# A change to a kernel

A Trainium2 kernel in raw Bass. Each change is traced through the code before it is run; then its result is given, and at the end why.

## The inputs

From the reference program:

~~~python
kernel_name = 'mk_hybrid_d2_jaxref_r8_eb51c3'
~~~

The reference program's inputs, by name, type and shape:

~~~text
L0_attn_a_x: float32 [4, 1024, 128]
L0_attn_a_Wq: float32 [128, 128]
L0_attn_a_Wk: float32 [128, 128]
L0_attn_a_Wv: float32 [128, 128]
L0_attn_b_Wq: float32 [128, 128]
L0_attn_b_Wk: float32 [128, 128]
L0_attn_b_Wv: float32 [128, 128]
L0_attn_b_Wff: float32 [128, 128]
L0_attn_b_bff: float32 [128]
L0_ffn_router_prob: float32 [4, 256, 4]
L0_ffn_norm_w: float32 [128]
L0_ffn_norm_b: float32 [128]
L0_ffn_q_w: float32 [128, 128]
L0_ffn_q_b: float32 [128]
L0_ffn_k_w: float32 [128, 128]
L0_ffn_k_b: float32 [128]
L0_ffn_v_w: float32 [128, 128]
L0_ffn_v_b: float32 [128]
L0_ffn_o_w: float32 [128, 128]
L0_ffn_o_b: float32 [128]
L1_attn_a_Wq: float32 [128, 1024]
L1_attn_a_bq: float32 [1024]
L1_attn_a_Wk: float32 [128, 1024]
L1_attn_a_bk: float32 [1024]
L1_attn_a_Wv: float32 [128, 1024]
L1_attn_a_bv: float32 [1024]
L1_attn_a_Wproj: float32 [1024, 128]
L1_attn_a_bproj: float32 [128]
L1_attn_a_wq_feat: float32 [64, 32]
L1_attn_a_wk_feat: float32 [64, 32]
L1_attn_b_Wq: float32 [128, 128]
L1_attn_b_Wk: float32 [128, 128]
L1_attn_b_Wv: float32 [128, 128]
L1_attn_b_Wg1: float32 [128, 16]
L1_attn_b_Wg2: float32 [16, 128]
L1_attn_b_bg2: float32 [128]
L1_attn_b_Wg: float32 [128, 128]
L1_attn_b_g_norm_w: float32 [8]
L1_attn_b_Wo: float32 [128, 128]
L1_ffn_router_ln_scale: float32 [128]
L1_ffn_router_ln_bias: float32 [128]
L1_ffn_router_w: float32 [8, 128]
L1_ffn_router_b: float32 [8]
L1_ffn_expert_ln_scale: float32 [8, 128]
L1_ffn_expert_ln_bias: float32 [8, 128]
L1_ffn_w1: float32 [8, 512, 128]
L1_ffn_b1: float32 [8, 512]
L1_ffn_w2: float32 [8, 128, 512]
L1_ffn_b2: float32 [8, 128]
~~~

## The kernel

This version passes the check below. Parts that the changes do not touch are left out, as marked.

~~~python
from contextlib import ExitStack
import concourse.bass as bass
from concourse import mybir
F32 = mybir.dt.float32
F32R = mybir.dt.float32r
BF16 = mybir.dt.bfloat16
ALU = mybir.AluOpType
ACT = mybir.ActivationFunctionType
AX = mybir.AxisListType.X
P = 128
D = 128
B = 4
T = 1024
TILES = T // P
NT = B * TILES
BANK = 512
MASKED = -1.0e30
LN_EPS = 1e-5
class Core:
    def __init__(self, nc, ctx):
        self.nc, self.ctx = nc, ctx
        self.x = ctx.enter_context(nc.sbuf_tensor("x_resident", [P, NT, D], F32))
        self.ident = ctx.enter_context(nc.sbuf_tensor("ident", [P, P], F32))
        self.ident_bf = ctx.enter_context(nc.sbuf_tensor("ident_bf", [P, P], BF16))
        self.minus_half = ctx.enter_context(nc.sbuf_tensor("minus_half", [P, 2 * TILES], F32))
        self.one = ctx.enter_context(nc.sbuf_tensor("one", [P, 1], F32))
        self.bank = ctx.enter_context(nc.psum_tensor("banks", [P, 8, BANK], F32))
        self.passed = nc.alloc_semaphore(name="passed")
        self.stage = ""
    def sem(self, name):
        return self.nc.alloc_semaphore(name=f"{self.stage}_{name}")
    def sbuf(self, stage_ctx, name, shape, dtype=F32):
        return stage_ctx.enter_context(self.nc.sbuf_tensor(f"{self.stage}_{name}", shape, dtype))
def wait_past(engine, semaphore, value):
    if not (isinstance(value, int) and value <= 0):
        engine.wait_ge(semaphore, value)
def wait_apart(core, engine, semaphore, value):
    engine.wait_ge(semaphore, value)
    engine.sem_inc(core.passed, 1)
def tile_at(x, tile):
    return x[:, bass.ds(tile, 1), :].rearrange("p o d -> p (o d)")
def load_stage(core, x_dram):
    nc = core.nc
    core.stage = "load"
# ... lines 45 to 66 left out
    core.stage = "store"
# ... lines 68 to 75 left out
class LayerNorm:
    STEPS = 2 * TILES
    def __init__(self, core, ctx, name="ln"):
        self.core = core
        self.stats = core.sbuf(ctx, f"{name}_stats", [P, TILES, 6])
        self.moments = core.sbuf(ctx, f"{name}_moments", [P, TILES, 2])
        self.rstd = core.sbuf(ctx, f"{name}_rstd", [P, TILES])
        self.padded = core.sbuf(ctx, f"{name}_padded", [P, TILES])
        self.steps = core.sem(f"{name}_steps")
        self.padded_ready = core.sem(f"{name}_padded_ready")
        self.scaled = core.sem(f"{name}_scaled")
    def moments_of(self, dve, it):
        before = it * self.STEPS
        for i in range(TILES):
            dve.bn_stats(self.stats[:, i, :], tile_at(self.core.x, it * TILES + i)).then_inc(self.steps, 1)
        wait_apart(self.core, dve, self.steps, before + TILES)
        for i in range(TILES):
            dve.bn_aggr(self.moments[:, i, :], self.stats[:, i, :]).then_inc(self.steps, 1)
    def rstd_of(self, pool, it):
        wait_apart(self.core, pool, self.steps, (it + 1) * self.STEPS)
        pool.tensor_scalar(self.padded[:], self.moments[:, :, 1], LN_EPS, None, ALU.add).then_inc(self.padded_ready, 1)
        pool.wait_ge(self.padded_ready, it + 1)
        pool.tensor_tensor(self.rstd[:], self.padded[:], self.core.minus_half[:, 0:TILES], ALU.pow).then_inc(self.scaled, 1)
def causal_stage(core, wq_t, wk_t, wv_t):
    nc, x, bank = core.nc, core.x, core.bank
    core.stage = "causal"
    scale = float(D) ** -0.5
    s_ = core.sem
    w_in, mask_made = s_("w_in"), s_("mask_made")
    normed, turned, ht_copied, projected, qkv_copied = (
        s_("normed"), s_("turned"), s_("ht_copied"), s_("projected"), s_("qkv_copied"))
    scored, masked, maxed, shifted, probs = s_("scored"), s_("masked"), s_("maxed"), s_("shifted"), s_("probs")
    p_turned, pt_copied, mixed, inverted, added = (
        s_("p_turned"), s_("pt_copied"), s_("mixed"), s_("inverted"), s_("added"))
    chunks = T // BANK
    groups = [(qt, g) for qt in range(TILES) for g in range(qt // 4 + 1)]
    NG = len(groups)
    with ExitStack() as ctx:
        sb = lambda name, shape, dtype=F32: core.sbuf(ctx, name, shape, dtype)
        ln = LayerNorm(core, ctx)
        wq, wk, wv = sb("wq", [P, D]), sb("wk", [P, D]), sb("wv", [P, D])
        above = sb("above", [P, P])
        h = sb("h", [P, TILES, D])
        h_t = sb("h_t", [P, T])
        q_t, k_t, v = sb("q_t", [P, T]), sb("k_t", [P, T]), sb("v", [P, TILES, D])
        top, shift, total, inverse = (sb("top", [P, TILES]), sb("shift", [P, TILES]), sb("total", [P, TILES]),
                                      sb("inverse", [P, TILES]))
# ... lines 123 to 140 left out
                def normalise(it):
                    dve.wait_ge(ln.scaled, it + 1)
                    wait_past(dve, turned, it * chunks)
                    for i in range(TILES):
                        dve.tensor_scalar(h[:, i, :], tile_at(x, it * TILES + i), ln.moments[:, i, 0:1],
                                          ln.rstd[:, i:i + 1], ALU.subtract, ALU.mult).then_inc(normed, 1)
# ... lines 147 to 276 left out
class Heads:
    GROUP = 4
    SLOTS = 3
    def __init__(self, core, ctx, name, heads, kind):
        nc = core.nc
        self.core, self.name, self.heads, self.kind = core, name, heads, kind
        self.width = D // heads
        self.groups = heads // self.GROUP
        self.total = B * self.groups
        self.pairs = [2, 1] if kind == F32R else [3, 2, 1]
        self.parts = len(self.pairs)
        self.rows = sum(self.pairs) * self.width
        self.span = min(n for n in (32, 64, 128) if n >= self.rows + 2)
        self.per_tile = min(2, P // self.span)
        self.slabs = self.GROUP // self.per_tile
        self.gw = self.GROUP * self.width
        shape = [self.total, self.slabs, self.per_tile, self.parts, self.width, T]
        dram_kind = F32 if kind == F32R else kind
        self.q_parts = nc.dram_tensor(f"{name}_q_parts", shape, dram_kind, kind="Internal").ap()
# ... lines 296 to 307 stand in the diff
    def rows_of(self, j, extra=0):
        base = j % self.per_tile * self.span
        return slice(base, base + self.rows + extra), j // self.per_tile
    def load(self, sp, n):
        k = n % self.SLOTS
        for h in range(self.per_tile):
            at = h * self.span
            for a, count in enumerate(self.pairs):
                end = at + count * self.width
                src = self.k_parts[n, :, h, 0:count].rearrange("s c e t -> (c e) s t")
                sp.dma_start(self.plain(self.k_stack[at:end, k]), src).then_inc(self.qk_in[k], 16)
                src = self.q_parts[n, :, h, a].rearrange("s e t -> e s t")
                for c in range(count):
                    rows = slice(at + c * self.width, at + (c + 1) * self.width)
                    sp.dma_start(self.plain(self.q_stack[rows, k]), src).then_inc(self.qk_in[k], 16)
                at = end
def experts(masked, lo, hi):
    if not masked:
        return [(lo, hi, D)]
    return [(2 * e, 2 * e + 2, D >> e) for e in range(lo // 2, hi // 2)]
def project_stage(core, hd, w, masked):
# ... lines 329 to 358 stand in the diff
                for tile, source in ((wq, w["q"]), (wk, w["k"]), (wv, w["v"])):
                    sp.dma_start(tile[:], source).then_inc(w_in, 16)
                sp.dma_start(out_bias[:], w["out_bias"].partition_broadcast(P)).then_inc(w_in, 16)
                if masked:
                    sp.dma_start(v_bias[:], w["v_bias"].partition_broadcast(P)).then_inc(w_in, 16)
                    for tile, source in ((q_bias, "q_bias"), (k_bias, "k_bias"), (norm_w, "norm_w"),
# ... lines 365 to 462 stand in the diff
                                vb = v_bias[:, g * hd.gw:(g + 1) * hd.gw].rearrange("p (j e) -> p j e", e=hd.width)
                                vb = vb.unsqueeze(1).broadcast_to([P, 4, hd.GROUP, hd.width])
# ... lines 465 to 543 stand in the diff
    s_ = core.sem
    G, W, T2 = hd.GROUP, hd.width, T // 2
    scale = float(D) ** -0.5
    LOADS, SLOTS, qk_in = hd.LOADS, hd.SLOTS, hd.qk_in
    q_stack, k_stack = hd.q_stack, hd.k_stack
# ... lines 549 to 551 left out
    shifted, probs, mixed, mix_copied, mix_turned, inverted, written = (
# ... lines 553 to 565 left out
    with ExitStack() as ctx:
        sb = lambda name, shape, dtype=F32: core.sbuf(ctx, name, shape, dtype)
# ... lines 568 to 574 left out
        with nc.Block() as block:
            @block.sync
            def _(sp):
                def shift_load(u):
                    qc = u % 2
                    sp.wait_ge(shift_copied, u + 1)
                    for part in range(2):
                        for h in range(hd.per_tile):
                            row = h * hd.span + hd.rows + part
# ... lines 584 to 590 stand in the diff
                    if u >= 2 and u % 2 == 0 and u // 2 + 2 < hd.total:
                        sp.wait_ge(shifted, u * ITEMS)
                        hd.load(sp, u // 2 + 2)
            @block.vector
            def _(dve):
# ... lines 596 to 600 left out
                def shifts(u):
# ... lines 602 to 605 left out
                    dve.tensor_scalar(shift[:, :, 0, :], top[:], -1.0, None, ALU.mult).then_inc(high_made, 1)
                    dve.wait_ge(high_made, u + 1)
                    dve.scalar_tensor_tensor(shift[:, :, 1, :], top[:], -1.0, shift[:, :, 0, :], ALU.mult,
                                             ALU.subtract).then_inc(shifts_made, 1)
                def write_mixed(u, at):
                    rows = bank[:, at, :].rearrange("p (i j r) -> p i j r", i=4, j=G)
                    dve.wait_ge(mix_turned, u + 1)
# ... lines 613 to 619 stand in the diff
                    maximum(0, m)
                shifts(0)
                for m in range(PAIRS // 2):
                    maximum(1, m)
# ... lines 624 to 635 left out
            def _(act):
                def exponential(u, kt, j):
                    n = 4 * kt + j
                    act.wait_ge(shifted, u * ITEMS + (n + 1))
                    if j == 0:
                        wait_past(act, mixed, u * TILES + (kt - 3))
                    act.activation(p[:, kt % 4, j, :], bank[:, ST + n % RING, :], ACT.Exp,
                                   scale=scale).then_inc(probs, 1)
                def copy_shifts(u):
                    act.wait_ge(shift_turned, u + 1)
                    wait_past(act, shift_in, (u - 1) * SHIFT_LOADS)
                    act.activation(shift_rows[:, u % 2, :], bank[0:8, special_place(u - 1) + 1, :],
                                   ACT.Copy).then_inc(shift_copied, 1)
                def copy_mix(u):
                    act.wait_ge(mixed, (u + 1) * TILES)
# ... lines 651 to 657 stand in the diff
                            exponential(u, kt, j)
                            if kt == 0 and j == 3 and u:
                                copy_mix(u - 1)
                            if kt == 5 and j == 1 and u + 1 < UNITS:
# ... lines 662 to 664 left out
            def _(pe):
# ... lines 666 to 706 left out
                def mix_values(u, kt, c):
# ... lines 708 to 711 left out
                    cols = slice(c * P * 2, (c + 1) * P * 2)
# ... lines 713 to 756 left out
def turns(engine, count, turn):
    turn(0, True, False)
    with engine.Fori(1, count - 1) as it:
        turn(it, False, False)
    turn(count - 1, False, True)
def output_stage(core, hd, masked):
    nc, x, bank = core.nc, core.x, core.bank
# ... lines 764 to 813 stand in the diff
        project_stage(core, hd, w, masked)
        attend_stage(core, hd)
        output_stage(core, hd, masked)
class Front:
    def __init__(self, core, ctx, second_eps=None, spare=0):
        self.core, self.second_eps = core, second_eps
        self.ln = LayerNorm(core, ctx)
        self.h = core.sbuf(ctx, "h", [P, TILES, D + spare])
        self.h_t = core.sbuf(ctx, "h_t", [P, T])
        self.normed, self.turned, self.copied = core.sem("normed"), core.sem("turned"), core.sem("ht_copied")
        if second_eps is not None:
            self.second, self.both = core.sbuf(ctx, "second", [P, TILES]), core.sbuf(ctx, "both", [P, TILES])
            self.small = core.sem("small")
# ... lines 827 to 829 left out
    def normalise(self, dve, it):
        ln = self.ln
        if self.second_eps is None:
            dve.wait_ge(ln.scaled, it + 1)
            rstd = ln.rstd
        else:
            dve.wait_ge(self.small, (it + 1) * 5)
            rstd = self.both
        dve.wait_ge(self.turned, it * 2)
        for i in range(TILES):
            dve.tensor_scalar(self.h[:, i, 0:D], tile_at(self.core.x, it * TILES + i), ln.moments[:, i, 0:1],
                              rstd[:, i:i + 1], ALU.subtract, ALU.mult).then_inc(self.normed, 1)
    def on_gpsimd(self, pool, it):
        ln = self.ln
# ... lines 844 to 846 left out
        second, small, base = self.second, self.small, it * 5
# ... lines 848 to 871 left out
def kernel_attention_stage(core, w):
    nc, x, bank = core.nc, core.x, core.bank
    core.stage = "lin"
    s_ = core.sem
    H, DH, F, HT = 16, 64, 32, 4
    w_in, filled, made = s_("w_in"), s_("filled"), s_("made")
    prepared, prep_copied = s_("prepared"), s_("prep_copied")
    featured, q_ready, biased, k_ready = s_("featured"), s_("q_ready"), s_("biased"), s_("k_ready")
# ... lines 880 to 883 left out
    projected, added, residual, tiles_added = s_("projected"), s_("added"), s_("residual"), s_("tiles_added")
    with ExitStack() as ctx:
        sb = lambda name, shape, dtype=F32: core.sbuf(ctx, name, shape, dtype)
        front = Front(core, ctx, spare=1)
        wq, wk, wv, wo = (sb(n, [DH, H, D]) for n in ("wq", "wk", "wv", "wo"))
        fq, fk = sb("fq", [DH, F]), sb("fk", [DH, F])
        bq, bk, bv = sb("bq", [DH, H]), sb("bk", [DH, H]), sb("bv", [DH, H])
        out_bias = sb("out_bias", [P, D])
# ... lines 892 to 895 left out
        ones = sb("ones", [P, 1])
# ... lines 897 to 924 left out
                def turn(it, first, last):
                    if not last:
                        front.on_gpsimd(pool, it + 1)
                    pool.wait_ge(front.normed, (it + 1) * TILES)
                    for i in range(TILES):
                        row = tile_at(x, it * TILES + i)
                        pool.tensor_tensor(row, row, out_bias[:], ALU.add).then_inc(residual, 1)
# ... lines 932 to 1004 left out
                def turn(it, first, last):
                    wait_past(act, projected, it * 2)
                    for n in range(8):
                        t, c = n // 2, n % 2
                        act.wait_ge(featured, it * 16 + (n + 1))
                        act.activation(q_f[:, t, c * BANK:(c + 1) * BANK], bank[:, 2 + n % 2, :], ACT.Exp,
                                       bias=bias_q[:, t:t + 1]).then_inc(q_ready, 1)
                    for i in range(TILES):
                        act.wait_ge(biased, it * TILES + (i + 1))
                        act.activation(k_f[:, i, :], k_raw[:, i % 2, :], ACT.Exp).then_inc(k_ready, 1)
                    if not last:
                        front.on_scalar(act, it + 1)
# ... lines 1017 to 1110 left out
class Mixture:
    GROUPS, PER = 4, EXPERTS // 4
    def __init__(self, core, ctx, name):
        nc = core.nc
        self.core, self.name = core, name
        core.stage = name
        sb = lambda n, shape, dtype=F32: core.sbuf(ctx, n, shape, dtype)
        self.w1 = [sb(f"w1_{part}", [P, EXPERTS, HIDDEN], F32R) for part in ("high", "low")]
        self.w2 = [sb(f"w2_{part}", [P, EXPERTS * HC, D], F32R) for part in ("high", "low")]
        self.raw_w1 = sb("raw_w1", [P, EXPERTS, HIDDEN])
        self.b1, self.raw_b1 = sb("b1_folded", [P, EXPERTS * HC]), sb("raw_b1", [P, EXPERTS * HC])
        self.scale, self.shift, self.b2 = sb("scale", [P, EXPERTS]), sb("shift", [P, EXPERTS]), sb("b2", [P, EXPERTS])
        self.x_parts = [sb(f"x_{part}", [P, T], F32R) for part in ("high0", "low0", "high1", "low1")]
        self.gates_t = nc.dram_tensor(f"{name}_gates_t", [EXPERTS, B * T], F32, kind="Internal").ap()
def mixture_layer(core, name, w):
    nc, x, bank = core.nc, core.x, core.bank
    E = EXPERTS
    CHUNKS, STEPS, LAG, RING, GATES = B * T // BANK, EXPERTS * HC, 5, 8, 4
# ... lines 1129 to 1135 left out
        core.stage = mx.name + "_r"
        s_ = core.sem
        w_in, small_in, mask_made, prep, prep_mm, widened = (
            s_("w_in"), s_("small_in"), s_("mask_made"), s_("prep"), s_("prep_mm"), s_("widened"))
# ... lines 1140 to 1146 left out
        hidden, active, high_cut, cut, met = s_("hidden"), s_("active"), s_("high_cut"), s_("cut"), s_("met")
        gated, summed, turned, added = s_("gated"), s_("summed"), s_("turned"), s_("added")
        sb = lambda name, shape, dtype=F32: core.sbuf(ctx, name, shape, dtype)
        core.stage = mx.name + "_f"
        front = Front(core, ctx, second_eps=ROUTER_EPS)
        core.stage = mx.name + "_r"
        wr, wr_scaled, scale, shift = sb("wr", [P, E]), sb("wr_scaled", [P, E]), sb("scale", [P, 1]), sb("shift", [P, 1])
        shift_wide = sb("shift_wide", [P, P])
        router_b, bias = sb("router_b", [P, E]), sb("bias", [P, E])
# ... lines 1156 to 1161 left out
        core.stage = mx.name + "_e"
# ... lines 1163 to 1166 left out
        part, total = sb("part", [P, BANK]), sb("total", [P, 2, BANK])
# ... lines 1168 to 1175 left out
                for tile, source in ((mx.scale, w["scale"]), (mx.shift, w["shift"]), (mx.raw_b1, w["b1"]),
                                     (mx.b2, w["b2"])):
# ... lines 1178 to 1373 left out
                def cut_high(n):
                    act.wait_ge(active, n + 1)
                    wait_past(act, met, n - RING + 1)
                    act.activation(h_parts[0][:, n % RING, :], h[:, n % RING, :], ACT.Copy).then_inc(high_cut, 1)
# ... lines 1378 to 1487 left out
    nc, x, bank = core.nc, core.x, core.bank
    core.stage = "rec"
    s_ = core.sem
    H, DH, RANK, PAIRS, UNITS = 16, 8, 16, 8, 16
    NORM, GATE_SCALE, Q_SCALE = 1e-5, 1.0 / 16.0, float(DH) ** -0.5
    w_in, filled, made, folded, fold_copied = s_("w_in"), s_("filled"), s_("made"), s_("folded"), s_("fold_copied")
    projected, proj_copied, gate_steps, gate_min, cut, rest_cut = (
        s_("projected"), s_("proj_copied"), s_("gate_steps"), s_("gate_min"), s_("cut"), s_("rest_cut"))
    gates_out, silu_ready = s_("gates_out"), s_("silu_ready")
    decay_spread, v_spread, k_spread, q_spread = s_("decay_spread"), s_("v_spread"), s_("k_spread"), s_("q_spread")
    decay_copied, v_copied, outer, scanned, read = (
        s_("decay_copied"), s_("v_copied"), s_("outer"), s_("scanned"), s_("read"))
    gathered, got, turned, squared, meaned, root_taken, root_steps, normed_out, silued = (
        s_("gathered"), s_("got"), s_("o_turned"), s_("squared"), s_("meaned"), s_("root_taken"), s_("root_steps"),
        s_("normed_out"), s_("silued"))
    DECAY, VALUE, KEY, QUERY, GATHERED, TAIL = 0, 1, 2, 4, 6, 7
    ORDER = (3, 0, 1, 2)
    y_turned, y_copied, out_done, added = s_("y_turned"), s_("y_copied"), s_("out_done"), s_("added")
    with ExitStack() as ctx:
        sb = lambda name, shape, dtype=F32: core.sbuf(ctx, name, shape, dtype)
        front = Front(core, ctx)
        wq, wk, wv, wg, wo = (sb(n, [P, D]) for n in ("wq", "wk", "wv", "wg", "wo"))
# ... lines 1510 to 1514 left out
        base = [sb(n, [P, T]) for n in ("q_t", "k_t", "v_t", "z_t")]
        size, floor, decay = sb("size", [P, T]), sb("floor", [P, T]), sb("decay", [P, T])
        high = [sb(f"{n}_high", [P, T], F32R) for n in ("q", "k", "v", "decay")]
# ... lines 1518 to 1881 left out
~~~

## The check

Each version is built for the chip and then run in the instruction-level simulator with its race detector on. The run must end, and the outputs must be finite and agree with the reference within bounds. A version can fail by a data race, a semaphore race, a deadlock, NaN or inf, wrong values, a read of memory that it has not written, or a refusal by the build. The simulator fills memory that was never written with NaN and refuses most reads of bytes that still belong to an earlier tile. The race detector takes semaphore waits and drains, with what follows from them, as order. Queue order serves between TensorE's matmuls and transposes, except in the row-tile case below; on another engine it does not order a compute instruction's write after an earlier compute instruction's read, whatever the distance. It also counts as data races, when nothing orders them, two engines on one PSUM bank and 32-partition quadrant, reads included; two matmuls from different row tiles of one tiling mode into one bank and quadrant; and two Pool instructions in which different Q7 cores both read or both write the same 16 partitions, the cores being counted from each operand's start partition. A wait on an engine's compute instruction covers its earlier compute instructions. Most reads of SBUF or PSUM bytes last written under another tensor's name are refused, padding included.

## Change 1, to the kernel above

~~~diff
--- before.py
+++ after.py
@@ -296,12 +296,12 @@
         self.k_parts = nc.dram_tensor(f"{name}_k_parts", shape, dram_kind, kind="Internal").ap()
         core.stage = name
         self.values = core.sbuf(ctx, "values", [P, self.total, TILES, self.GROUP * 32])
-        self.mixed = core.sbuf(ctx, "mixed", [P, self.total, TILES, self.gw])
+        self.mixed = core.sbuf(ctx, "mixed", [P, B, TILES, D])
         self.q_stack = core.sbuf(ctx, "q_stack", [P, self.SLOTS, self.slabs, T], kind)
         self.k_stack = core.sbuf(ctx, "k_stack", [P, self.SLOTS, self.slabs, T], kind)
         self.wo, self.wo_in = core.sbuf(ctx, "wo", [P, D]), core.sem("wo_in")
         self.qk_in = [core.sem(f"qk_in{k}") for k in range(self.SLOTS)]
-        self.parts_out = core.sem("parts_out")
+        self.parts_out = [core.sem(f"parts_out{k}") for k in range(2)]
         self.LOADS = self.per_tile * (self.parts + sum(self.pairs))
     def plain(self, ap):
         return ap.bitcast(F32) if self.kind == F32R else ap
@@ -329,30 +329,36 @@
     nc, x, bank = core.nc, core.x, core.bank
     core.stage = hd.name + "_p"
     s_ = core.sem
-    w_in, pads_set = s_("w_in"), s_("pads_set")
-    normed, residual = s_("normed"), s_("residual")
-    turned, ht_copied, projected, qk_copied, v_copied = (
-        s_("turned"), s_("ht_copied"), s_("projected"), s_("qk_copied"), s_("v_copied"))
-    cut, ones_set, parts_out = s_("cut"), s_("ones_set"), hd.parts_out
+    w_in, counted, factored, both_made, grow_made = (
+        s_("w_in"), s_("counted"), s_("factored"), s_("both_made"), s_("grow_made"))
+    normed, grown, biased, pads_set, ones_set = (
+        s_("normed"), s_("grown"), s_("biased"), s_("pads_set"), s_("ones_set"))
+    turned, ht_copied, projected, v_copied = s_("turned"), s_("ht_copied"), s_("projected"), s_("v_copied")
+    high_cut, rest_cut, second_cut, last_cut, parts_out = (
+        s_("high_cut"), s_("rest_cut"), s_("second_cut"), s_("last_cut"), hd.parts_out)
     chunks = T // BANK
     NW = len(w) - 1
+    STATS = 2 * TILES
+    FACTORS = 10 if masked else 2
+    last_sem = last_cut if hd.parts == 3 else rest_cut
+    LASTS = 1 if hd.parts == 3 else 2
     with ExitStack() as ctx:
         sb = lambda name, shape, dtype=F32: core.sbuf(ctx, name, shape, dtype)
-        ln = LayerNorm(core, ctx)
+        stats, moments = sb("stats", [P, B, TILES, 6]), sb("moments", [P, B, TILES, 2])
+        padded, rstd = sb("padded", [P, B, TILES]), sb("rstd", [P, B, TILES])
         wq, wk, wv = sb("wq", [P, D]), sb("wk", [P, D]), sb("wv", [P, D])
         out_bias = sb("out_bias", [P, D])
         if masked:
             q_bias, k_bias, norm_w, norm_b = (sb(n, [P, 1]) for n in ("q_bias", "k_bias", "norm_w", "norm_b"))
             v_bias = sb("v_bias", [P, D])
-            second, both = sb("second", [P, TILES]), sb("both", [P, TILES])
-            small = s_("small")
-            first = sb("first", [P, TILES, D])
-        h = sb("h", [P, TILES, D])
-        h_t = sb("h_t", [P, T])
-        q_t, k_t = sb("q_t", [P, T]), sb("k_t", [P, T])
+            second, both = sb("second", [P, B, TILES]), sb("both", [P, B, TILES])
+            grow, fall = sb("grow", [P, B, TILES]), sb("fall", [P, B, TILES])
+        h = sb("h", [P, 2, TILES, D])
+        h_t = sb("h_t", [P, 2, T])
+        parts = [sb(n, [P, 2, hd.parts, T], hd.kind) for n in ("q_cut", "k_cut")]
         rest = sb("rest", [P, 2, T]) if hd.parts == 3 else None
-        parts = [sb("q_cut", [P, hd.parts, T], hd.kind), sb("k_cut", [P, hd.parts, T], hd.kind)]
-        CUTS = 2 * hd.parts - 2
+        def cols(c):
+            return slice(c * BANK, (c + 1) * BANK)
         with nc.Block() as block:
             @block.sync
             def _(sp):
@@ -365,98 +371,104 @@
                                          (norm_b, "norm_b")):
                         sp.dma_start(tile[:], w[source].rearrange("(d o) -> d o", o=1)).then_inc(w_in, 16)
                 sp.dma_start(hd.wo[:], w["o"]).then_inc(hd.wo_in, 16)
-                def store(it):
+                def store(b):
                     for n, dram in enumerate((hd.q_parts, hd.k_parts)):
-                        sp.wait_ge(cut, (it * 2 + (n + 1)) * CUTS)
+                        sp.wait_ge(last_sem, (2 * b + n + 1) * LASTS)
                         for part in range(hd.parts):
-                            dst = dram[bass.ds(it * hd.groups, hd.groups), :, :, part].rearrange(
+                            dst = dram[b * hd.groups:(b + 1) * hd.groups, :, :, part].rearrange(
                                 "g s h e t -> (g s h) e t")
-                            sp.dma_start(dst, hd.plain(parts[n][:, part, :])).then_inc(parts_out, 16)
+                            sp.dma_start(dst, hd.plain(parts[n][:, b % 2, part, :])).then_inc(parts_out[b % 2], 16)
                 store(0)
+                store(1)
                 sp.wait_ge(ones_set, hd.SLOTS)
-                sp.wait_ge(parts_out, 32 * hd.parts)
+                sp.wait_ge(parts_out[0], 32 * hd.parts)
                 for n in range(2):
                     hd.load(sp, n)
-                with sp.Fori(1, B) as it:
-                    store(it)
+                for b in range(2, B):
+                    store(b)
             @block.gpsimd
             def _(pool):
-                def factors(it):
-                    ln.rstd_of(pool, it)
-                    if masked:
-                        base = it * 5
-                        pool.wait_ge(ln.scaled, it + 1)
-                        pool.tensor_tensor(second[:], ln.rstd[:], ln.rstd[:], ALU.mult).then_inc(small, 1)
-                        pool.wait_ge(small, base + 1)
-                        pool.tensor_tensor(second[:], second[:], ln.moments[:, :, 1], ALU.mult).then_inc(small, 1)
-                        wait_apart(core, pool, small, base + 2)
-                        pool.tensor_scalar(second[:], second[:], LN_EPS, None, ALU.add).then_inc(small, 1)
-                        pool.wait_ge(small, base + 3)
-                        pool.tensor_tensor(second[:], second[:], core.minus_half[:, 0:TILES], ALU.pow).then_inc(small, 1)
-                        pool.wait_ge(small, base + 4)
-                        pool.tensor_tensor(both[:], second[:], ln.rstd[:], ALU.mult).then_inc(small, 1)
-                def residuals(it):
-                    pool.wait_ge(normed, (it + 1) * TILES * (2 if masked else 1))
-                    for i in range(TILES):
-                        row = tile_at(x, it * TILES + i)
-                        if masked:
-                            pool.tensor_tensor(row, row, first[:, i, :], ALU.add).then_inc(residual, 1)
-                    if masked:
-                        wait_apart(core, pool, residual, it * 2 * TILES + TILES)
+                def factors(b):
+                    done = b * FACTORS
+                    power = core.minus_half[:, 0:TILES]
+                    pool.wait_ge(counted, (b + 1) * STATS)
+                    pool.tensor_scalar(padded[:, b], moments[:, b, :, 1], LN_EPS, None, ALU.add).then_inc(factored, 1)
+                    pool.wait_ge(factored, done + 1)
+                    pool.tensor_tensor(rstd[:, b], padded[:, b], power, ALU.pow).then_inc(factored, 1)
+                    if not masked:
+                        return
+                    pool.wait_ge(factored, done + 2)
+                    pool.tensor_tensor(second[:, b], rstd[:, b], rstd[:, b], ALU.mult).then_inc(factored, 1)
+                    pool.wait_ge(factored, done + 3)
+                    pool.tensor_tensor(second[:, b], second[:, b], moments[:, b, :, 1], ALU.mult).then_inc(factored, 1)
+                    pool.wait_ge(factored, done + 4)
+                    pool.tensor_scalar(second[:, b], second[:, b], LN_EPS, None, ALU.add).then_inc(factored, 1)
+                    pool.wait_ge(factored, done + 5)
+                    pool.tensor_tensor(second[:, b], second[:, b], power, ALU.pow).then_inc(factored, 1)
+                    pool.wait_ge(factored, done + 6)
+                    pool.tensor_tensor(both[:, b], second[:, b], rstd[:, b], ALU.mult).then_inc(factored, 1)
+                    pool.tensor_tensor(fall[:, b], moments[:, b, :, 0], rstd[:, b], ALU.mult).then_inc(factored, 1)
+                    pool.tensor_scalar(grow[:, b], rstd[:, b], 1.0, None, ALU.add).then_inc(factored, 1)
+                    pool.wait_ge(factored, done + 8)
+                    pool.tensor_scalar(fall[:, b], fall[:, b], -1.0, None, ALU.mult).then_inc(factored, 1)
+                def add_bias(b):
+                    pool.wait_ge(*((grown, (b + 1) * TILES) if masked else (normed, (b + 1) * TILES)))
                     for i in range(TILES):
                         m = experts(masked, 0, TILES)[i // 2][2] if masked else D
-                        row = tile_at(x, it * TILES + i)[:, 0:m]
-                        pool.tensor_tensor(row, row, out_bias[:, 0:m], ALU.add).then_inc(residual, 1)
-                per_sequence = TILES * (2 if masked else 1)
-                factors(0)
-                wait_apart(core, pool, normed, per_sequence)
-                factors(1)
+                        row = x[:, b * TILES + i, 0:m]
+                        pool.tensor_tensor(row, row, out_bias[:, 0:m], ALU.add).then_inc(biased, 1)
+                for b in range(B):
+                    factors(b)
                 pool.wait_ge(w_in, 16 * NW)
-                residuals(0)
-                with pool.Fori(1, B - 1) as it:
-                    residuals(it)
-                    factors(it + 1)
-                residuals(B - 1)
-                pool.wait_ge(residual, B * TILES * (2 if masked else 1))
+                for b in range(B):
+                    add_bias(b)
+                pool.wait_ge(biased, B * TILES)
             @block.vector
             def _(dve):
-                def normalise(it):
-                    if masked:
-                        dve.wait_ge(small, (it + 1) * 5)
-                        wait_past(dve, residual, it * 2 * TILES)
-                    else:
-                        dve.wait_ge(ln.scaled, it + 1)
-                    wait_past(dve, turned, it * chunks)
-                    rstd = both if masked else ln.rstd
+                def moments_of(b):
                     for i in range(TILES):
-                        dve.tensor_scalar(h[:, i, :], tile_at(x, it * TILES + i), ln.moments[:, i, 0:1],
-                                          rstd[:, i:i + 1], ALU.subtract, ALU.mult).then_inc(normed, 1)
-                    if masked:
-                        for i in range(TILES):
-                            dve.tensor_scalar(first[:, i, :], tile_at(x, it * TILES + i), ln.moments[:, i, 0:1],
-                                              ln.rstd[:, i:i + 1], ALU.subtract, ALU.mult).then_inc(normed, 1)
-                def cut_parts(it, n, whole):
-                    done = (it * 2 + n) * CUTS
-                    dve.wait_ge(qk_copied, it * 4 + 2 * (n + 1))
-                    wait_past(dve, parts_out, it * 32 * hd.parts)
-                    dve.tensor_copy(parts[n][:, 0, :], whole[:]).then_inc(cut, 1)
-                    dve.wait_ge(cut, done + 1)
-                    if hd.parts == 2:
-                        dve.tensor_tensor(parts[n][:, 1, :], whole[:], hd.plain(parts[n][:, 0, :]),
-                                          ALU.subtract).then_inc(cut, 1)
-                        return
-                    dve.tensor_tensor(rest[:, n, :], whole[:], parts[n][:, 0, :], ALU.subtract).then_inc(cut, 1)
-                    dve.wait_ge(cut, done + 2)
-                    dve.tensor_copy(parts[n][:, 1, :], rest[:, n, :]).then_inc(cut, 1)
-                    dve.wait_ge(cut, done + 3)
-                    dve.tensor_tensor(parts[n][:, 2, :], rest[:, n, :], parts[n][:, 1, :],
-                                      ALU.subtract).then_inc(cut, 1)
-                def store_values(it):
+                        dve.bn_stats(stats[:, b, i, :], x[:, b * TILES + i, :]).then_inc(counted, 1)
+                    dve.wait_ge(counted, b * STATS + TILES)
+                    for i in range(TILES):
+                        dve.bn_aggr(moments[:, b, i, :], stats[:, b, i, :]).then_inc(counted, 1)
+                def normalise(b):
+                    dve.wait_ge(counted, (b + 1) * STATS)
+                    dve.wait_ge(factored, b * FACTORS + (7 if masked else 2))
+                    wait_past(dve, turned, (b - 1) * chunks)
+                    factor = both if masked else rstd
+                    for i in range(TILES):
+                        dve.tensor_scalar(h[:, b % 2, i, :], x[:, b * TILES + i, :], moments[:, b, i, 0:1],
+                                          factor[:, b, i:i + 1], ALU.subtract, ALU.mult).then_inc(normed, 1)
+                def cut_rest(b, n):
+                    for c in range(chunks):
+                        done = 4 * b + 2 * n + c
+                        dve.wait_ge(high_cut, done + 1)
+                        high = hd.plain(parts[n][:, b % 2, 0, cols(c)])
+                        whole = bank[:, 2 + 2 * n + c, :]
+                        if hd.parts == 2:
+                            wait_past(dve, parts_out[b % 2], b // 2 * 32 * hd.parts)
+                            dst = parts[n][:, b % 2, 1, cols(c)]
+                        else:
+                            wait_past(dve, last_cut, 2 * b + n - 1)
+                            wait_past(dve, second_cut, 2 * b + n - 1)
+                            dst = rest[:, n, cols(c)]
+                        if masked:
+                            bias = (q_bias, k_bias)[n]
+                            dve.scalar_tensor_tensor(dst, whole, bias[:], high, ALU.add,
+                                                     ALU.subtract).then_inc(rest_cut, 1)
+                        else:
+                            dve.tensor_tensor(dst, whole, high, ALU.subtract).then_inc(rest_cut, 1)
+                def cut_last(b, n):
+                    dve.wait_ge(second_cut, 2 * b + n + 1)
+                    wait_past(dve, parts_out[b % 2], b // 2 * 32 * hd.parts)
+                    dve.tensor_tensor(parts[n][:, b % 2, 2, :], rest[:, n, :], parts[n][:, b % 2, 1, :],
+                                      ALU.subtract).then_inc(last_cut, 1)
+                def store_values(b):
                     for c in range(2):
-                        dve.wait_ge(projected, it * 6 + (5 + c))
+                        dve.wait_ge(projected, b * 6 + (5 + c))
                         for g in range(hd.groups):
-                            dst = hd.values[:, bass.ds(it * hd.groups + g, 1), 4 * c:4 * c + 4, :].rearrange(
-                                "p o i (j r) -> p (o i) j r", r=32)[:, :, :, 0:hd.width]
+                            dst = hd.values[:, b * hd.groups + g, 4 * c:4 * c + 4, :].rearrange(
+                                "p i (j r) -> p i j r", r=32)[:, :, :, 0:hd.width]
                             src = bank[:, 6 + c, :].rearrange("p (i g j e) -> p g i j e", g=hd.groups, j=hd.GROUP,
                                                               e=hd.width)[:, g]
                             if masked:
@@ -465,79 +477,110 @@
                                 dve.tensor_tensor(dst, src, vb, ALU.add).then_inc(v_copied, 1)
                             else:
                                 dve.tensor_copy(dst, src).then_inc(v_copied, 1)
-                def turn(it, first_turn, last_turn):
-                    if first_turn:
-                        ln.moments_of(dve, 0)
-                        normalise(0)
-                    if not last_turn:
-                        dve.wait_ge(normed, (it + 1) * TILES * (2 if masked else 1))
-                        ln.moments_of(dve, it + 1)
-                    cut_parts(it, 0, q_t)
-                    if not last_turn:
-                        normalise(it + 1)
-                    cut_parts(it, 1, k_t)
-                    if first_turn:
-                        dve.wait_ge(w_in, 16 * NW)
-                    store_values(it)
-                turns(dve, B, turn)
+                moments_of(0)
+                moments_of(1)
+                normalise(0)
+                moments_of(2)
+                moments_of(3)
+                normalise(1)
+                dve.wait_ge(w_in, 16 * NW)
+                for b in range(B):
+                    cut_rest(b, 0)
+                    cut_rest(b, 1)
+                    if hd.parts == 3:
+                        cut_last(b, 0)
+                    if b + 2 < B:
+                        normalise(b + 2)
+                    store_values(b)
+                    if hd.parts == 3:
+                        cut_last(b, 1)
             @block.scalar
             def _(act):
                 def ones(dst, shape):
                     source = core.ident[:, 0:1].unsqueeze(2).broadcast_to([P] + shape)
                     return act.activation(dst, source, ACT.Identity, bias=core.one[:], scale=0.0)
-                for k in range(hd.SLOTS):
-                    ones(hd.k_stack[:, k], [hd.slabs, T]).then_inc(ones_set, 1)
-                act.wait_ge(w_in, 16 * NW)
-                with act.Fori(0, B) as it:
-                    act.wait_ge(projected, it * 6)
+                def copy_turned(b):
                     for c in range(chunks):
-                        act.wait_ge(turned, it * chunks + (c + 1))
-                        dst = h_t[:, c * BANK:(c + 1) * BANK]
+                        act.wait_ge(turned, b * chunks + (c + 1))
+                        wait_past(act, projected, (b - 1) * 6)
+                        dst = h_t[:, b % 2, cols(c)]
                         if masked:
                             act.activation(dst, bank[:, c, :], ACT.Identity, bias=norm_b[:],
                                            scale=norm_w[:]).then_inc(ht_copied, 1)
                         else:
                             act.activation(dst, bank[:, c, :], ACT.Copy).then_inc(ht_copied, 1)
-                    act.wait_ge(cut, it * 2 * CUTS)
-                    for n, whole in enumerate((q_t, k_t)):
-                        for c in range(chunks):
-                            act.wait_ge(projected, it * 6 + (2 * n + c + 1))
-                            dst = whole[:, c * BANK:(c + 1) * BANK]
-                            if masked:
-                                act.activation(dst, bank[:, 2 + 2 * n + c, :], ACT.Identity,
-                                               bias=(q_bias, k_bias)[n][:]).then_inc(qk_copied, 1)
-                            else:
-                                act.activation(dst, bank[:, 2 + 2 * n + c, :], ACT.Copy).then_inc(qk_copied, 1)
-                    pads = hd.values[:, bass.ds(it * hd.groups, hd.groups)].rearrange(
+                def grow_rows(b):
+                    act.wait_ge(factored, (b + 1) * FACTORS)
+                    act.wait_ge(normed, (b + 1) * TILES)
+                    for i in range(TILES):
+                        row = x[:, b * TILES + i, :]
+                        act.activation(row, row, ACT.Identity, bias=fall[:, b, i:i + 1],
+                                       scale=grow[:, b, i:i + 1]).then_inc(grown, 1)
+                def cut_high(b, n):
+                    wait_past(act, parts_out[b % 2], b // 2 * 32 * hd.parts)
+                    for c in range(chunks):
+                        act.wait_ge(projected, b * 6 + (2 * n + c + 1))
+                        dst, src = parts[n][:, b % 2, 0, cols(c)], bank[:, 2 + 2 * n + c, :]
+                        if masked:
+                            act.activation(dst, src, ACT.Identity, bias=(q_bias, k_bias)[n][:]).then_inc(high_cut, 1)
+                        else:
+                            act.activation(dst, src, ACT.Copy).then_inc(high_cut, 1)
+                def cut_second(b, n):
+                    act.wait_ge(rest_cut, 4 * b + 2 * n + 2)
+                    act.activation(parts[n][:, b % 2, 1, :], rest[:, n, :], ACT.Copy).then_inc(second_cut, 1)
+                def fill_pads(b):
+                    pads = hd.values[:, b * hd.groups:(b + 1) * hd.groups].rearrange(
                         "p g i (j r) -> p (g i j) r", r=32)[:, :, hd.width:32]
                     ones(pads, [hd.groups * TILES * hd.GROUP, 32 - hd.width]).then_inc(pads_set, 1)
+                for k in range(hd.SLOTS):
+                    ones(hd.k_stack[:, k], [hd.slabs, T]).then_inc(ones_set, 1)
+                act.wait_ge(w_in, 16 * NW)
+                copy_turned(0)
+                copy_turned(1)
+                for b in range(B):
+                    if masked:
+                        grow_rows(b)
+                    for n in range(2):
+                        cut_high(b, n)
+                    if hd.parts == 3:
+                        cut_second(b, 0)
+                    if b + 2 < B:
+                        copy_turned(b + 2)
+                    if hd.parts == 3:
+                        cut_second(b, 1)
+                    fill_pads(b)
             @block.tensor
             def _(pe):
-                pe.wait_ge(w_in, 16 * NW)
-                with pe.Fori(0, B) as it:
+                def turn(b):
                     for c in range(chunks):
-                        if masked:
-                            pe.wait_ge(normed, it * 2 * TILES + 4 * (c + 1))
-                        else:
-                            pe.wait_ge(normed, it * TILES + 4 * (c + 1))
+                        pe.wait_ge(normed, b * TILES + 4 * (c + 1))
+                        wait_past(pe, ht_copied, (b - 1) * chunks + c + 1)
                         for i in range(4):
-                            last = pe.transpose(bank[:, c, i * P:(i + 1) * P], h[:, 4 * c + i, :], core.ident[:])
+                            last = pe.transpose(bank[:, c, i * P:(i + 1) * P], h[:, b % 2, 4 * c + i, :], core.ident[:])
                         last.then_inc(turned, 1)
-                    pe.wait_ge(ht_copied, it * chunks + chunks)
-                    pe.wait_ge(qk_copied, it * 4)
+                def project(b):
+                    pe.wait_ge(ht_copied, (b + 1) * chunks)
                     for n, weight in enumerate((wq, wk)):
                         for c in range(chunks):
+                            wait_past(pe, rest_cut, 4 * (b - 1) + 2 * n + c + 1)
                             for lo, hi, m in experts(masked, 4 * c, 4 * c + 4):
                                 last = pe.matmul(bank[:, 2 + 2 * n + c, (lo - 4 * c) * P:(hi - 4 * c) * P],
-                                                 weight[0:m, :], h_t[0:m, lo * P:hi * P], start=True, stop=True)
+                                                 weight[0:m, :], h_t[0:m, b % 2, lo * P:hi * P], start=True, stop=True)
                             last.then_inc(projected, 1)
-                    pe.wait_ge(v_copied, it * 2 * hd.groups)
                     for c in range(2):
+                        wait_past(pe, v_copied, (2 * (b - 1) + c + 1) * hd.groups)
                         for lo, hi, m in experts(masked, 4 * c, 4 * c + 4):
                             for t in range(lo, hi):
                                 last = pe.matmul(bank[:, 6 + c, (t - 4 * c) * P:(t - 4 * c + 1) * P],
-                                                 h_t[0:m, t * P:(t + 1) * P], wv[0:m, :], start=True, stop=True)
+                                                 h_t[0:m, b % 2, t * P:(t + 1) * P], wv[0:m, :], start=True, stop=True)
                         last.then_inc(projected, 1)
+                pe.wait_ge(w_in, 16 * NW)
+                turn(0)
+                turn(1)
+                for b in range(B):
+                    project(b)
+                    if b + 2 < B:
+                        turn(b + 2)
 def attend_stage(core, hd):
     nc, bank = core.nc, core.bank
     core.stage = hd.name + "_a"
@@ -584,7 +627,8 @@
                             heads = slice(part * G + h, part * G + G, hd.per_tile)
                             sp.dma_start(hd.plain(q_stack[row:row + 1, slot(u), :, qc * T2:(qc + 1) * T2]),
                                          hd.plain(shift_rows[heads, qc, :])).then_inc(shift_in, 16)
-                sp.wait_ge(hd.parts_out, 32 * hd.parts * B)
+                for k in range(2):
+                    sp.wait_ge(hd.parts_out[k], 16 * hd.parts * B)
                 hd.load(sp, 2)
                 for u in range(UNITS):
                     shift_load(u)
@@ -613,7 +657,9 @@
                     wait_past(dve, written, u)
                     dve.reciprocal(inverse[:], rows[:, :, :, W]).then_inc(inverted, 1)
                     dve.wait_ge(inverted, u + 1)
-                    dst = hd.mixed[:, u // 2, u % 2 * 4:u % 2 * 4 + 4, :].rearrange("p i (j e) -> p i j e", e=W)
+                    b, g = u // 2 // hd.groups, u // 2 % hd.groups
+                    dst = hd.mixed[:, b, u % 2 * 4:u % 2 * 4 + 4, g * hd.gw:(g + 1) * hd.gw].rearrange(
+                        "p i (j e) -> p i j e", e=W)
                     dve.tensor_tensor(dst, rows[:, :, :, 0:W], inverse[:].unsqueeze(3).broadcast_to([P, 4, G, W]),
                                       ALU.mult).then_inc(written, 1)
                 for m in range(PAIRS):
@@ -651,7 +697,8 @@
                     wait_past(act, mix_turned, u)
                     act.activation(mix[:], bank[:, MIX, :], ACT.Copy).then_inc(mix_copied, 1)
                 copy_shifts(0)
-                act.wait_ge(hd.parts_out, 32 * hd.parts * B)
+                for k in range(2):
+                    act.wait_ge(hd.parts_out[k], 16 * hd.parts * B)
                 for u in range(UNITS):
                     for kt in range(TILES):
                         for j in range(G):
@@ -764,50 +811,52 @@
     core.stage = hd.name + "_o"
     s_ = core.sem
     wo = hd.wo
-    staged, turned, copied, projected, added = (
-        s_("staged"), s_("turned"), s_("copied"), s_("projected"), s_("added"))
+    turned, copied, projected, added = s_("turned"), s_("copied"), s_("projected"), s_("added")
+    ADDS = len(experts(masked, 0, 4))
     with ExitStack() as ctx:
-        sb = lambda name, shape, dtype=F32: core.sbuf(ctx, name, shape, dtype)
-        m_, m_t = sb("m", [P, TILES, D]), sb("m_t", [P, T])
+        m_t = core.sbuf(ctx, "m_t", [P, 2, T])
         with nc.Block() as block:
             @block.vector
             def _(dve):
-                with dve.Fori(0, B) as it:
-                    dve.wait_ge(turned, it * 2)
-                    for g in range(hd.groups):
-                        src = hd.mixed[:, bass.ds(it * hd.groups + g, 1)].rearrange("p o i c -> p (o i) c")
-                        dve.tensor_copy(m_[:, :, g * hd.gw:(g + 1) * hd.gw], src).then_inc(staged, 1)
+                for b in range(B):
                     for c in range(2):
-                        dve.wait_ge(projected, it * 2 + (c + 1))
+                        dve.wait_ge(projected, b * 2 + (c + 1))
                         for lo, hi, m in experts(masked, 4 * c, 4 * c + 4):
-                            row = x[:, bass.ds(it * TILES + lo, hi - lo), 0:m]
-                            src = bank[:, 4 + c, (lo - 4 * c) * P:(hi - 4 * c) * P].rearrange(
+                            row = x[:, b * TILES + lo:b * TILES + hi, 0:m]
+                            src = bank[:, 4 + b % 2 * 2 + c, (lo - 4 * c) * P:(hi - 4 * c) * P].rearrange(
                                 "p (i d) -> p i d", d=D)[:, :, 0:m]
                             dve.tensor_tensor(row, row, src, ALU.add).then_inc(added, 1)
             @block.scalar
             def _(act):
-                with act.Fori(0, B) as it:
+                for b in range(B):
                     for c in range(2):
-                        act.wait_ge(turned, it * 2 + (c + 1))
-                        act.wait_ge(projected, it * 2)
-                        act.activation(m_t[:, c * BANK:(c + 1) * BANK], bank[:, c, :], ACT.Copy).then_inc(copied, 1)
+                        act.wait_ge(turned, b * 2 + (c + 1))
+                        wait_past(act, projected, (b - 1) * 2)
+                        act.activation(m_t[:, b % 2, c * BANK:(c + 1) * BANK], bank[:, b % 2 * 2 + c, :],
+                                       ACT.Copy).then_inc(copied, 1)
             @block.tensor
             def _(pe):
+                def turn(b):
+                    for c in range(2):
+                        wait_past(pe, copied, (b - 2) * 2 + c + 1)
+                        for i in range(4):
+                            last = pe.transpose(bank[:, b % 2 * 2 + c, i * P:(i + 1) * P], hd.mixed[:, b, 4 * c + i, :],
+                                                core.ident[:])
+                        last.then_inc(turned, 1)
                 pe.wait_ge(hd.wo_in, 16)
-                with pe.Fori(0, B) as it:
-                    pe.wait_ge(staged, (it + 1) * hd.groups)
+                turn(0)
+                turn(1)
+                for b in range(B):
                     for c in range(2):
-                        for i in range(4):
-                            last = pe.transpose(bank[:, c, i * P:(i + 1) * P], m_[:, 4 * c + i, :], core.ident[:])
-                        last.then_inc(turned, 1)
-                    pe.wait_ge(added, it * len(experts(masked, 0, TILES)) * (1 if masked else 2))
-                    for c in range(2):
-                        pe.wait_ge(copied, it * 2 + (c + 1))
+                        pe.wait_ge(copied, b * 2 + (c + 1))
+                        wait_past(pe, added, ((b - 2) * 2 + c + 1) * ADDS)
                         for lo, hi, m in experts(masked, 4 * c, 4 * c + 4):
                             for t in range(lo, hi):
-                                last = pe.matmul(bank[:, 4 + c, (t - 4 * c) * P:(t - 4 * c) * P + m],
-                                                 m_t[0:m, t * P:(t + 1) * P], wo[0:m, 0:m], start=True, stop=True)
+                                last = pe.matmul(bank[:, 4 + b % 2 * 2 + c, (t - 4 * c) * P:(t - 4 * c) * P + m],
+                                                 m_t[0:m, b % 2, t * P:(t + 1) * P], wo[0:m, 0:m], start=True, stop=True)
                         last.then_inc(projected, 1)
+                    if b + 2 < B:
+                        turn(b + 2)
 def heads_layer(core, name, heads, w, masked, kind):
     with ExitStack() as ctx:
         hd = Heads(core, ctx, name, heads, kind)
~~~

### Trace

1. The diff, hunk by hunk.
 - Heads: `mixed` becomes [P, B, TILES, D], and `parts_out` becomes two semaphores.
 - project_stage allocation: `h`, `h_t`, `q_cut` and `k_cut` gain two slots. `stats`, `moments`, `padded`, `rstd`, `second` and `both` gain a B axis. `grow` and `fall` are new; `q_t`, `k_t` and `first` go. The semaphores are renamed.
 - project_stage bodies: SP, Pool, DVE, ACT and PE are unrolled over b. PSUM banks are 0-1 for turns, 2-5 for q/k and 6-7 for v.
 - attend_stage: two waits on `parts_out[k]`, and a new `mixed` index.
 - output_stage: unrolled, no staging copy, banks 0-3 for turns and 4-7 for products.

2. `mixed`. Since `total = B * groups` and `groups * gw = D`, its size stays 16384 bytes per partition. `write_mixed` sets `b, g = u // 2 // hd.groups, u // 2 % hd.groups`. With groups 2, u=5 gives b=1, g=0, rows 4-7, columns 0 to gw. Every (b, row, g) is reached once. The tensor name is one and the same, so the output transposes read written bytes.

3. `parts_out`. Each store(b) issues 2 * parts DMAs of 16, that is 32*parts on `parts_out[b % 2]`. `wait_past(..., b // 2 * 32 * hd.parts)` gives 0 for b=0,1 (skipped) and 32*parts for b=2,3, which is all of store(b-2). Attend waits 16*parts*B = 64*parts per parity, two stores' worth. Could store(2) fill the count early? Its q part is issued after `last_sem` reaches (2*2+1)*LASTS, so after `cut_high(2,0)` and the DVE's first wait on that semaphore. Later waits for the same value are already met.

4. SP loads 0 and 1 after `sp.wait_ge(parts_out[0], 32 * hd.parts)`. Does load 1 belong to b=0? Only with groups >= 2. The earlier version likewise loaded both after the first store alone, with store 1 issued afterwards, so a passing run implies groups >= 2. Consistent.

5. Statistics. `moments_of(b)`: eight bn_stats, a wait for b*16+8, eight bn_aggr. Pool waits for (b+1)*16, which is 16, 32, 48, 64. Masked factors count padded 1, rstd 2, second 3 to 6, both 7, fall 8, grow 9, negated fall 10. The wait for done+8 covers fall before its in-place negation. `normalise` waits for b*10+7 (both) and ACT for (b+1)*10. Unmasked: 2 and b*2+2. The `wait_apart` calls in `moments_of` and `factors` become plain waits; plain waits before Pool and DVE instructions also stand elsewhere, and the condition waited for is the same.

6. x under masking. ACT does x*(1+rstd) - mean*rstd after `normed` reaches (b+1)*8. That equals x + (x-mean)*rstd. DVE has finished both bn_stats and normalise on those rows by then. Pool adds the bias after `grown` reaches (b+1)*8. Unmasked, Pool waits for `normed`. Ordered in both modes.

7. h, h_t and banks 0-1. normalise(2) waits turned >= 2, the transposes of b=0 from slot 0. turn(1), c=0 waits ht_copied >= 1, the copy of bank 0; turn(3), c=1 waits for 6. copy_turned(2) waits projected >= 6, so project(0) has read h_t slot 0; copy_turned(3) waits for 12. project(b) waits ht_copied >= 2(b+1).

8. Banks 2-5, read by ACT and DVE. Is that a bank conflict? DVE waits `high_cut` >= 4b+2n+c+1, so ACT has left that bank. PE waits rest_cut >= 4(b-1)+2n+c+1, and rest_cut follows high_cut, so both readers are covered. For b=1, n=1, c=1 that is 4. Banks 6-7: `v_copied` >= (2(b-1)+c+1)*groups, matching the c-then-g order of store_values.

9. Cuts. `rest[:, n]` is rewritten at b after last_cut and second_cut >= 2b+n-1; for b=1, n=0 that is 1, the q entries of b=0. cut_last waits second_cut >= 2b+n+1. store waits last_cut (one per tensor) or rest_cut (two per tensor), and DVE's waits carry the ACT writes with them. `q_cut` slot 0 is reused at b=2 only after parts_out. Operands: `scalar_tensor_tensor` takes one PSUM tensor, an SBUF pointer and an SBUF tensor, so the single PSUM input that the Trainium skill's PSUM page allows is kept. PSUM reads go to SBUF outputs. The bias tiles are covered by w_in waits on ACT, DVE and Pool.

10. A cycle? ACT's b=0: cut_high, cut_second(0,0) needing rest_cut 2, then copy_turned(2). The last needs turn(2), which needs normalise(2) on DVE after cut_last(0,0), which needs second_cut 1, already issued. PE reaches turn(2) after project(0), whose first-trip waits are met. Then cut_second(0,1) has rest_cut 4, and DVE's cut_last(0,1) gets second_cut 2. project(1) needs rest_cut 1 to 4 and store_values(0), both earlier on DVE. At b=2, cut_high waits for store(0), which needs last_cut 2. At b=3 nothing new is turned. No cycle appears.

11. Output stage. turn(2), c=0 waits copied >= 1 before bank 0 is rewritten; turn(3), c=1 waits for 4. m_t slot at b=2 waits projected >= 2, at b=3 for 4. Matmul into bank 4 at b=2 waits added >= ADDS, with ADDS 2 masked and 1 plain, the exact adds per c. Each x add touches its own rows. Row tiles all start at partition 0, as `h_t[0:m]` and `m_t[0:m]` show.

12. Space, taking 16 heads with F32R: x and constants about 17.2 KB, values 65536, mixed 16384, two stacks 49152 and wo 512 make about 148.8 KB. project adds h 8192, h_t 8192, cuts 32768 and about 4.4 KB of small tiles, giving near 202.4 KB against the Trainium skill's SBUF page figure of about 208 KiB usable (212992 bytes). About 10 KB remain.

13. Semaphores. Per heads layer project allocates 18 where it had 14 or 15, parts_out one more and output one fewer, so three or four extra, with `both_made` and `grow_made` never used. The Trainium skill's overview gives 256 per core; the total depends on left-out lines and cannot be formed.

14. Weighing. The riskiest new access is the double read of banks 2-5 by ACT and DVE, closed by `dve.wait_ge(high_cut, done + 1)` and by PE's wait on `rest_cut`. Slot reuse in the cut tiles is closed by the per-parity `parts_out`. No printed line yields a fault; the semaphore total is the remaining uncertainty. The forecast is a pass.

Verdict before the run: it passes the check (chance of passing: 77 in 100).

### Result

The version passed the check. It also gave the right result on a Trainium2 chip.

## Why change 1 passed

A near version failed with a semaphore race:

~~~text
SemaphoreRace: SP (I-1091) waits for semaphore $108 nested1_parts_out >= 64, which can be met by SP (I-1078) (incremented it to 16), SP (I-1079) (incremented it to 32), SP (I-1081) (incremented it to 48), SP (I-1082) (incremented it to 64) and also by SP (I-1084) (incremented it to 80), SP (I-1085) (incremented it to 96), SP (I-1087) (incremented it to 112), SP (I-1088) (incremented it to 128): on hardware the wait may pass after either.
~~~

From that version to this one:

~~~diff
--- before.py
+++ after.py
@@ -302,5 +302,5 @@
         self.wo, self.wo_in = core.sbuf(ctx, "wo", [P, D]), core.sem("wo_in")
         self.qk_in = [core.sem(f"qk_in{k}") for k in range(self.SLOTS)]
-        self.parts_out = core.sem("parts_out")
+        self.parts_out = [core.sem(f"parts_out{k}") for k in range(2)]
         self.LOADS = self.per_tile * (self.parts + sum(self.pairs))
     def plain(self, ap):
@@ -378,9 +378,9 @@
                             dst = dram[b * hd.groups:(b + 1) * hd.groups, :, :, part].rearrange(
                                 "g s h e t -> (g s h) e t")
-                            sp.dma_start(dst, hd.plain(parts[n][:, b % 2, part, :])).then_inc(parts_out, 16)
+                            sp.dma_start(dst, hd.plain(parts[n][:, b % 2, part, :])).then_inc(parts_out[b % 2], 16)
                 store(0)
                 store(1)
                 sp.wait_ge(ones_set, hd.SLOTS)
-                sp.wait_ge(parts_out, 32 * hd.parts)
+                sp.wait_ge(parts_out[0], 32 * hd.parts)
                 for n in range(2):
                     hd.load(sp, n)
@@ -447,5 +447,5 @@
                         whole = bank[:, 2 + 2 * n + c, :]
                         if hd.parts == 2:
-                            wait_past(dve, parts_out, (b - 1) * 32 * hd.parts)
+                            wait_past(dve, parts_out[b % 2], b // 2 * 32 * hd.parts)
                             dst = parts[n][:, b % 2, 1, cols(c)]
                         else:
@@ -461,5 +461,5 @@
                 def cut_last(b, n):
                     dve.wait_ge(second_cut, 2 * b + n + 1)
-                    wait_past(dve, parts_out, (b - 1) * 32 * hd.parts)
+                    wait_past(dve, parts_out[b % 2], b // 2 * 32 * hd.parts)
                     dve.tensor_tensor(parts[n][:, b % 2, 2, :], rest[:, n, :], parts[n][:, b % 2, 1, :],
                                       ALU.subtract).then_inc(last_cut, 1)
@@ -518,5 +518,5 @@
                                        scale=grow[:, b, i:i + 1]).then_inc(grown, 1)
                 def cut_high(b, n):
-                    wait_past(act, parts_out, (b - 1) * 32 * hd.parts)
+                    wait_past(act, parts_out[b % 2], b // 2 * 32 * hd.parts)
                     for c in range(chunks):
                         act.wait_ge(projected, b * 6 + (2 * n + c + 1))
@@ -628,5 +628,6 @@
                             sp.dma_start(hd.plain(q_stack[row:row + 1, slot(u), :, qc * T2:(qc + 1) * T2]),
                                          hd.plain(shift_rows[heads, qc, :])).then_inc(shift_in, 16)
-                sp.wait_ge(hd.parts_out, 32 * hd.parts * B)
+                for k in range(2):
+                    sp.wait_ge(hd.parts_out[k], 16 * hd.parts * B)
                 hd.load(sp, 2)
                 for u in range(UNITS):
@@ -697,5 +698,6 @@
                     act.activation(mix[:], bank[:, MIX, :], ACT.Copy).then_inc(mix_copied, 1)
                 copy_shifts(0)
-                act.wait_ge(hd.parts_out, 32 * hd.parts * B)
+                for k in range(2):
+                    act.wait_ge(hd.parts_out[k], 16 * hd.parts * B)
                 for u in range(UNITS):
                     for kt in range(TILES):
~~~

The place most easily broken is the wait that lets SP load parts back while a second store is already in flight. This version issues `store(0)` and `store(1)` before that wait; the two-slot cut tiles make this possible. Each store issues 2 * parts DMAs of 16.

In the near version all of them raised one `parts_out`. The message shows the wait for 64 (parts = 2) met by the first store's increments to 16, 32, 48 and 64, and also by the second store's to 80, 96, 112 and 128. Nothing orders the second store's increments after the wait or after the first store's increments, so 64 could be reached with part of the first store not landed. The message states that rule; the Trainium skill's DMA page gives the same one: two DMAs in flight on one semaphore can fill each other's count.

Here `.then_inc(parts_out[b % 2], 16)` and `sp.wait_ge(parts_out[0], 32 * hd.parts)` leave only store 0's increments on the semaphore at that point. `store(2)` raises it again, but SP issues it after the wait. Its data also depends on `cut_high(2, 0)`, where ACT waits for `parts_out[0]` at `b // 2 * 32 * hd.parts`. The old kernel needed no split there: it issued `store(0)`, waited, and only then entered the loop of stores.

The trace in hindsight. The forecast was right. Step 3 decided it: it tested whether `store(2)` could fill the count of `parts_out` early. It found per-parity counts of 32*parts and the wait on `cut_high(2,0)`. It did not set out the hazard the split removes, `store(1)` in flight during the wait on store 0.

Step 13's count holds: the diff lists 18 new names against 11 old, plus those of `LayerNorm` (three) and `small` if masked, so 14 or 15. With `parts_out` one more and output one fewer, the net rise is three or four.

Step 4 rested on inference about groups, and step 12 assumed 16 heads. The pass settles the doubt about the semaphore total and space.

To carry over. When a change issues a second DMA store before the wait on the first, check that the two raise different semaphores or that the second's increments are ordered after the first's, and that each semaphore's next store is issued only after the waits on its earlier count or after the increments those waits count.
